# A change to a kernel

A Trainium2 kernel in Tile. Each change is traced through the code before it is run; then its result is given, and at the end why.

## The inputs

From the reference program:

~~~python
kernel_name = 'mk_prb_d1_jaxref_r2_013e1a'
_drawn_inputs = setup_inputs
def setup_inputs(seed: int=0):
    np.random.seed(seed)
    _w = jnp.asarray
    def _L0_attn_setup():
        import jax, jax.numpy as jnp
        import numpy as np
        H = 2048
        D = H // 4
        key = jax.random.key(seed)
        k1, k2, k3, k4, k5 = jax.random.split(key, 5)
        x = jax.random.normal(k1, (4, 2048, H), dtype=jnp.float32)
        s_in = 1.0 / np.sqrt(H)
        Wqkv = jax.random.normal(k2, (H, 3 * D), dtype=jnp.float32) * s_in
        bqkv = jax.random.normal(k3, (3 * D,), dtype=jnp.float32) * 0.01
        Wo = jax.random.normal(k4, (D, H), dtype=jnp.float32) * (1.0 / np.sqrt(D))
        bo = jax.random.normal(k5, (H,), dtype=jnp.float32) * 0.01
        return {'x': x, 'Wqkv': Wqkv, 'bqkv': bqkv, 'Wo': Wo, 'bo': bo}
    _L0_attn_in = _L0_attn_setup()
    def _L0_ffn_setup():
        import jax, jax.numpy as jnp
        import numpy as np
        IN_F = 2048
        OUT_F = 2048
        RANK = 8
        NUM_EXPERTS = 64
        TOP_K = 16
        ROUTER_DIM = 16
        ALPHA = 32
        SCALING = ALPHA / TOP_K
        BOTTLENECK = NUM_EXPERTS * RANK
        key = jax.random.key(seed)
        ks = jax.random.split(key, 5)
        x = jax.random.normal(ks[0], (4, 2048, IN_F), dtype=jnp.float32)
        bound_a = float(np.sqrt(6.0 / IN_F))
        A_w = jax.random.uniform(ks[1], (BOTTLENECK, IN_F), jnp.float32, -bound_a, bound_a)
        B_w = jax.random.normal(ks[2], (OUT_F, BOTTLENECK), dtype=jnp.float32) * 0.02
        Wq_w = jax.random.normal(ks[3], (ROUTER_DIM, IN_F), dtype=jnp.float32) * 0.02
        keys = jax.random.normal(ks[4], (NUM_EXPERTS, ROUTER_DIM), dtype=jnp.float32) * 0.01
        return {'x': x, 'A_w': A_w, 'B_w': B_w, 'Wq_w': Wq_w, 'keys': keys}
    _L0_ffn_in = _L0_ffn_setup()
    _d = {'L0_attn_x': _L0_attn_in['x'], 'L0_attn_Wqkv': _L0_attn_in['Wqkv'], 'L0_attn_bqkv': _L0_attn_in['bqkv'], 'L0_attn_Wo': _L0_attn_in['Wo'], 'L0_attn_bo': _L0_attn_in['bo'], 'L0_ffn_A_w': _L0_ffn_in['A_w'], 'L0_ffn_B_w': _L0_ffn_in['B_w'], 'L0_ffn_Wq_w': _L0_ffn_in['Wq_w'], 'L0_ffn_keys': _L0_ffn_in['keys']}
    _x0 = _d['L0_attn_x']
    _d['L0_attn_x'] = jax.random.normal(jax.random.fold_in(jax.random.key(seed), 1), (2, 2048, 2048), dtype=_x0.dtype)
    del _x0
    return _d
def setup_inputs(seed=0):
    import zlib
    import numpy as np
    out = dict(_drawn_inputs(seed))
    spreads = {}
    factors = {'L0_attn_bqkv': 5.802, 'L0_attn_bo': 5.737}
    for name, (base, spread) in spreads.items():
        noise = np.random.default_rng([zlib.crc32(name.encode()), seed]).standard_normal(out[name].shape)
        drawn = base * np.exp(spread * noise) if base else spread * noise
        out[name] = jnp.asarray(drawn.astype(out[name].dtype))
    for name, factor in factors.items():
        out[name] = (out[name] * factor).astype(out[name].dtype)
    return out
~~~

## The kernel

This version passes the check below. Parts that the changes do not touch are left out, as marked.

~~~python
from contextlib import ExitStack
import concourse.bass as bass
import concourse.tile as tile
from concourse import mybir
from concourse.masks import make_identity
from concourse._compat import with_exitstack
F32 = mybir.dt.float32
FR = mybir.dt.float32r
AF = mybir.ActivationFunctionType
ALU = mybir.AluOpType
AX = mybir.AxisListType
PSUM = bass.MemoryType.PSUM
DRAM = bass.MemoryType.DRAM
P = 128
C = 2048
NCH = C // P
D = 512
ND = D // P
NE = 64
RANK = 8
RD = 16
TOPK = 16
T = 512
NT = T // P
VH = (D + RD) // 2
EPS = 1e-5
SCALE = 1.0 / (512.0 ** 0.5)
LOW = -3.0e38
def raw(ap):
    return ap.bitcast(F32)
class Ring:
    def __init__(self, pool, *tags):
        self.pool, self.tags, self.n = pool, tags, 0
    def __call__(self, shape, dtype, name):
# ... lines 35 to 39 left out
        whole = self.pool.tile([shape[0], n], dtype, name=name, tag=t, bufs=1)
# ... lines 41 to 46 left out
PASSES = ((1, 0), (0, 1), (0, 0))
@with_exitstack
def attn_ffn_kernel(ctx: ExitStack, tc, x, xT, wq, wv, wob, bqk, bv, bo, keysT, out):
    nc = tc.nc
    NTOK = x.shape[0]
    SEQ = 2048
    NB = NTOK // T
    BPB = SEQ // T
    NK = SEQ // P
    HC = NCH // 2
    NFP = 6
    dram = ctx.enter_context(tc.tile_pool(name="scratch", bufs=1, space=DRAM))
    const = ctx.enter_context(tc.tile_pool(name="const", bufs=1))
    sb = ctx.enter_context(tc.tile_pool(name="sb", bufs=1))
    psum = ctx.enter_context(tc.tile_pool(name="psum", bufs=1, space=PSUM))
    def big(*js):
        return Ring(sb, *(f"B{j}" for j in js))
    def wide(*js):
        return Ring(sb, *(f"G{j}" for j in js))
    def half(*js):
        return Ring(sb, *(f"H{j}" for j in js))
    def mid(*js):
        return Ring(sb, *(f"h{j}" for j in js))
    order = [(f"B{j}", 1024) for j in range(37)] + [(f"G{j}", 17 * 64) for j in range(10)]
    order += [(f"h{j}", 9 * 64) for j in range(4)] + [(f"H{j}", 512) for j in range(9)]
    for tag, words in order:
        sb.tile([P, words], F32, name=f"slot{tag}", tag=tag, bufs=1)
    def acc():
        return psum.tile([P, T], F32, name="acc", tag="acc", bufs=7)
    def misc(shape=None):
        return psum.tile(shape or [P, T], F32, name="misc", tag="misc", bufs=1)
    ident = const.tile([P, P], F32, name="ident")
    make_identity(nc, ident)
    nhalf = const.tile([P, NT], F32, name="nhalf")
    nc.gpsimd.memset(nhalf, -0.5)
    last = {}
    def behind(*keys):
        ctx_ = ExitStack()
        for k in keys:
            ctx_.enter_context(tc.issue_after(last[k].ins))
        return ctx_
    def split_hi(hi, src):
        return nc.scalar.copy(hi, src)
    def split_lo(lo, src, hi, eng=None):
        return (eng or nc.vector).tensor_tensor(lo, src, raw(hi), ALU.subtract)
    def product(ps, st, mv, first, end):
        for n, (a_, b_) in enumerate(PASSES):
            last["pe"] = nc.tensor.matmul(
                ps, st(a_), mv(b_), start=first and n == 0, stop=end and n == 2
            )
    def scratch(name, n):
        return [dram.tile([P, 2, T], F32, name=f"{name}{j}") for j in range(n)]
    q_d, k_d = ([scratch(f"{c}_d{i}_", 2) for i in range(NB)] for c in "qk")
    qs_d = [scratch(f"qs_d{j}_", 4) for j in range(NB // 2)]
    kp_d = [
        [dram.tile([P, 2, n, 2, 2, P], F32, name=f"kp_d{kb}_{s}") for s, n in enumerate((2, 2, 2, 1))]
# ... lines 103 to 105 left out
    oz_d = [dram.tile([2, ND, P, T], F32, name=f"oz_d{i}") for i in range(NB)]
    sq_d = [[dram.tile([P, HC * P], F32, name=f"sq_d{k}_{fp}") for fp in range(NFP)] for k in range(4)]
    sv_d = [[dram.tile([P, HC // 2, VH], F32, name=f"sv_d{k}_{g}") for g in range(2)] for k in range(4)]
    tw_d = [[dram.tile([P, 2, 2, T], F32, name=f"tw_d{p}_{kk}") for kk in range(ND)] for p in range(2)]
    def oz_at(i, kind, c):
        return oz_d[i][c // 2, 2 * kind + c % 2]
    pending = []
    def store(dst, src):
        pending.append((dst, src))
    def flush():
        for dst, src in pending:
            last["store"] = nc.sync.dma_start(dst, src)
        pending.clear()
# ... lines 119 to 131 left out
    bv_sb = const.tile([P, ND], F32, name="bv_sb")
    kblk = const.tile([P, NT, NE], F32, name="kblk")
    bqk_sb = const.tile([P, 2 * ND], F32, name="bqk_sb")
    def constants():
        nc.sync.dma_start(bqk_sb, bqk)
        nc.sync.dma_start(bv_sb, bv)
        nc.gpsimd.memset(kblk, 0.0)
        for t in range(NT):
            nc.sync.dma_start(kblk[32 * t : 32 * t + RD, t, :], keysT)
    def rstd(dst, var, n):
        ve = const.tile([P, NT], F32, name="ve", bufs=2)
        nc.vector.tensor_scalar(ve[:, :n], var, EPS, None, ALU.add)
        nc.gpsimd.tensor_tensor(dst, ve[:, :n], nhalf[:, :n], ALU.pow)
    def row_stats(mv, xs, parts, st):
        for xt in xs:
            for h in range(xt.shape[1] // 512):
                nc.vector.bn_stats(st[:, parts, :], xt[:, h * 512 : (h + 1) * 512])
                parts += 1
        if parts == 4:
            nc.vector.bn_aggr(mv, st)
        return parts
    def stats_steps(i, r, cols, out):
        v, tiles = {}, {}
        per = C // cols
        def load(k):
            if k < NT * per:
                t, c = divmod(k, per)
                tiles[k] = r([P, cols], F32, "xs")
                r0 = i * T + t * P
                with behind("hi"):
                    nc.scalar.dma_start(tiles[k], x[r0 : r0 + P, c * cols : (c + 1) * cols])
        def rows(k):
            t, c = divmod(k, per)
            if k == 0:
                v["mv"] = const.tile([P, NT, 2], F32, name="mv", bufs=2)
                for n in range(len(r.tags) - 2):
                    load(n)
            if c == 0:
                v["st"] = const.tile([P, 4, 6], F32, name="st6", bufs=2)
                v["parts"] = 0
            load(k + len(r.tags) - 2)
            v["parts"] = row_stats(v["mv"][:, t, :], [tiles[k]], v["parts"], v["st"])
        def chain():
            mr = v["mr"] = const.tile([P, 2, NT], F32, name="mr", bufs=2)
            nc.vector.tensor_copy(mr[:, 0, :], v["mv"][:, :, 0])
            rstd(mr[:, 1, :], v["mv"][:, :, 1], NT)
        def spread_out():
            pt = misc([2 * NT, P])
            nc.tensor.transpose(pt, v["mr"].rearrange("p a t -> p (a t)"), ident)
            ts = const.tile([2 * NT, P], F32, name="ts", bufs=1)
            nc.scalar.copy(ts, pt)
            sd = dram.tile([2 * NT, P], F32, name=f"sd{i}")
# ... lines 184 to 192 left out
    def norm(i, mb):
        xn = []
        for c in range(NCH):
            xc = r_xc([P, T], F32, "xc")
            nc.sync.dma_start(xc, xT[c * P : (c + 1) * P, i * T : (i + 1) * T])
            nc.vector.tensor_tensor(xc, xc, mb[:, 0, :], ALU.subtract)
            nc.vector.tensor_tensor(xc, xc, mb[:, 1, :], ALU.mult)
            xh = r_xh([P, 2, T], FR, "xh")
            split_hi(xh[:, 0, :], xc)
            split_lo(xh[:, 1, :], xc, xh[:, 0, :])
            xn.append(xh)
        return xn
    def weights(src, shape, eng=None, queue=None, ring=None):
        ws = (ring or r_ws)([P, *shape], F32, "ws")
        issued = (queue or nc.sync).dma_start(ws, src)
        if queue is None:
            last["sp"] = issued
        wh = r_wh([P, 2, *shape], FR, "wh")
        last["hi"] = split_hi(wh[:, 0], ws)
        last["dve"] = split_lo(wh[:, 1], ws, wh[:, 0], eng)
        return wh
    def values_out(i, t, h, r, qr, ps, u=None):
        n0 = RD if h == 0 else 0
        at = 0 if h == 0 else VH - RD
        vs = r([P, 2, VH], FR, "vs")
        if u is None:
            v = ps
            if h == 0:
                nc.scalar.copy(qr[:, t, :RD], ps[:, :RD])
        else:
            v = raw(vs[:, 1, :])
            nc.vector.tensor_tensor(v[:, n0:], ps[:, n0:VH], u[:, n0:], ALU.add)
        last["ev"] = split_hi(vs[:, 0, n0:], v[:, n0:VH])
        split_lo(vs[:, 1, n0:], v[:, n0:VH], vs[:, 0, n0:])
        store(v_d[i][t][:, :, at : at + VH - n0], raw(vs[:, :, n0:]))
    def wv_piece(h, c2, eng=None, queue=None, ring=None):
        ch, cc = divmod(2 * c2, HC)
        return weights(wv[h, ch, :, cc : cc + 2, :], [2, VH], eng, queue, ring)
    def router_in():
        qr = const.tile([P, NT, 32], F32, name="qr", bufs=1)
        nc.gpsimd.memset(qr, 0.0)
        return qr
    def values(i, xn, steps):
        qr = router_in()
# ... lines 237 to 256 left out
    def first_block():
        xs0 = [r_xs, r_xs, r_xs] + [big(j) for j in range(16, 21)]
        xn = [r_xh([P, 2, T], FR, "xh") for c in range(NCH)]
        rows, mv = {}, const.tile([P, NT, 2], F32, name="mv", bufs=2)
        rs = const.tile([P, NT], F32, name="rs")
        nm = const.tile([P, NT], F32, name="nm")
        def load(t, cols):
            rows[t] = [xs0[2 * t + c]([P, 1024], F32, "xs") for c in range(2)]
            for c in range(2):
                for h in range(1024 // cols):
                    a = h * cols
                    (nc.scalar if t == 0 and c else nc.sync).dma_start(
                        rows[t][c][:, a : a + cols],
                        x[t * P : (t + 1) * P, c * 1024 + a : c * 1024 + a + cols],
                    )
        def normal(t):
            st = const.tile([P, 4, 6], F32, name="st6", bufs=2)
            row_stats(mv[:, t, :], rows[t], 0, st)
            last["nm"] = nc.vector.tensor_scalar(nm[:, t : t + 1], mv[:, t, 0:1], -1.0, None, ALU.mult)
            rstd(rs[:, t : t + 1], mv[:, t, 1:2], 1)
        def scale(t):
            for n in range(4):
                c, h = divmod(n, 2)
                v = rows[t][c][:, h * 512 : (h + 1) * 512]
                if n < 3:
                    last["row"] = nc.vector.tensor_scalar(
                        v, v, mv[:, t, 0:1], rs[:, t : t + 1], ALU.subtract, ALU.mult
                    )
                else:
                    nc.scalar.activation(v, v, AF.Identity, bias=nm[:, t : t + 1])
                    last["mul"] = nc.scalar.mul(v, v, rs[:, t : t + 1])
        def turn(t, g0=0, g1=NCH // 4):
            sl = slice(t * P, (t + 1) * P)
            for g in range(g0, g1):
                pt = acc()
                for j in range(4):
                    c = 4 * g + j
                    k = (c % 8) * P
                    nc.tensor.transpose(pt[:, j * P : (j + 1) * P], rows[t][c // 8][:, k : k + P], ident)
                for part in range(2):
                    for j in range(4):
                        hi, lo = (xn[4 * g + j][:, a, sl] for a in range(2))
                        pj = pt[:, j * P : (j + 1) * P]
                        if part == 0:
                            split_hi(hi, pj)
                        else:
                            last["row"] = split_lo(lo, pj, hi)
        r_w0 = Ring(sb, "h0", "h1", "h2", "h3", "B25", "B26", "B32", "B33")
        def mul(ps, wh, t, c2):
            sl = slice(t * P, (t + 1) * P)
            for cc in range(2):
                c = 2 * c2 + cc
                product(
                    ps[:, :VH], lambda a: xn[c][:, a, sl], lambda b: wh[:, b, cc, :],
                    c == 0, c == NCH - 1,
                )
# ... lines 313 to 322 left out
        def pieces(n):
            with behind("row", "nm", "mul"):
                while len(wh) < n:
                    eng = nc.gpsimd if 2 <= len(wh) < 5 else None
                    wh.append(wv_piece(0, len(wh), eng, ring=r_w0))
        pieces(1)
        turn(0, 0, 2)
        pieces(3)
        turn(0, 2, 4)
        pieces(5)
        load(1, 1024)
        ps = [acc() for t in range(NT)]
        for t in range(NT):
            if t + 1 < NT:
                with behind("row"):
                    normal(t + 1)
            if t == 0:
                pieces(6)
                load(2, 1024)
            for c2 in range(N2):
                if t + 1 < NT and c2 == 2:
# ... lines 344 to 348 left out
                if t + 1 < NT and c2 == 6:
                    with behind("pe"):
                        turn(t + 1)
                mul(ps[t], wh[c2], t, c2)
        qr = router_in()
        for t in range(NT):
            with behind("row"):
                values_out(0, t, 0, r_ev, qr, ps[t])
        flush()
        ps = [acc() for t in range(NT)]
        for c2 in range(N2):
            w = wv_piece(1, c2)
            for t in range(NT):
                mul(ps[t], w, t, c2)
        for t in range(NT):
            values_out(0, t, 1, r_ev, qr, ps[t])
        return xn, qr
    def router(qr):
        pt = misc([P, P])
        nc.tensor.transpose(pt, qr.rearrange("p t r -> p (t r)"), ident)
        qT = r_qT([P, P], F32, "qT")
        nc.scalar.copy(qT, pt)
        return qT
    def choose(qT):
# ... lines 373 to 377 left out
        sc = r_sc([P, NT, NE], F32, "sc")
        nc.scalar.copy(sc, psc)
        wk = r_wk([P, NT, NE], F32, "wk")
        m8 = const.tile([P, NT, 2, 8], F32, name="m8")
# ... lines 382 to 389 left out
        nc.scalar.activation(sc, sc, AF.Exp)
        nc.vector.scalar_tensor_tensor(wk, wk, LOW, sc, ALU.is_equal, ALU.mult)
        sm = const.tile([P, NT], F32, name="sm")
        nc.vector.tensor_reduce(sm, wk, AX.X, ALU.add)
        nc.vector.reciprocal(sm, sm)
        nc.vector.tensor_scalar(sm, sm, 2.0, None, ALU.mult)
        nc.vector.tensor_tensor(
            wk, wk, sm.unsqueeze(2).to_broadcast([P, NT, NE]), ALU.mult
        )
        return wk
    def gates(i, wk):
# ... lines 401 to 407 left out
        gd = dram.tile([NE, RANK, T], F32, name=f"gd{i}")
# ... lines 409 to 414 left out
    def gate(gf, n):
        g = r_g([P, T], F32, "g")
        nc.sync.dma_start(g, gf[n * P : (n + 1) * P, :])
        return g
    def feature_out(i, f, ps, gx, u=None):
        kind, n = divmod(f, ND)
        if kind < 2:
# ... lines 422 to 428 left out
        else:
# ... lines 430 to 435 left out
            store(oz_at(i, 0, n), zt)
    def ftile(i, f, xn, gx, then=None):
        ps = acc()
        kind, dc = divmod(f, ND)
# ... lines 440 to 459 left out
    def four_sums(w00, w01, w10, w11, dst):
        tt = nc.gpsimd.tensor_tensor
        tt(w11, w10, w11, ALU.add)
        tt(w10, w00, w10, ALU.subtract)
        tt(w00, w11, w00, ALU.subtract)
        tt(w01, w01, w00, ALU.subtract)
        with behind("store"):
            for k, w in enumerate((w11, w00, w10, w01)):
                nc.sync.dma_start(dst(k), w)
    def value_sums_in(m):
        w = {}
        for fh in range(2):
            for ch in range(2):
                w[fh, ch] = r_ws([P, 2, VH], F32, "ws")
                nc.sync.dma_start(w[fh, ch], wv[fh, ch, :, 2 * m : 2 * m + 2, :])
        return w
    def value_sums(m, w):
        four_sums(
            w[0, 0], w[0, 1], w[1, 0], w[1, 1],
            lambda k: sv_d[k][m // 2][:, 2 * (m % 2) : 2 * (m % 2) + 2, :],
        )
    PHASES = ("P1", "P2", "P6", "P5", "P3", "P7", "P4")
    WHERE = {"P1": (0, 0), "P2": (0, 1), "P4": (1, 1), "P5": 0, "P6": 1, "P7": 2, "P3": 3}
    GROUPS = ((10, 11, 12, 13), (16, 17, 18, 19), (20, 21, 0, 1), (2, 3, 4, 5))
    T_SLOTS = (14, 15, 30, 31, 22, 23, 24, 36, 34, 35, 32, 33)
    PAIRS = range(1, NB // 2)
    NCP = HC // 2
    xg, tsp, gfs, stat_steps = {}, {}, {}, {}
    ITEMS = {
# ... lines 489 to 516 left out
        def load(cp):
            t = big(group[cp])([P, 2, T], F32, "xq")
            c0 = (ch * HC + 2 * cp) * P
            i = 2 * j + a
            nc.sync.dma_start(
                t, xT[c0 : c0 + 2 * P, i * T : (i + 1) * T].rearrange("(k p) t -> p k t", p=P)
            )
            xg[j, ch, a, cp] = t
        def norm(cp):
            t, mb = xg[j, ch, a, cp], mbs[2 * j + a]
            nc.vector.tensor_tensor(t, t, mb[:, 0:1, :].to_broadcast([P, 2, T]), ALU.subtract)
            nc.vector.tensor_tensor(t, t, mb[:, 1:2, :].to_broadcast([P, 2, T]), ALU.mult)
# ... lines 529 to 532 left out
    def split_steps(j, ph, ch, a):
        def one(cp):
            t = xg[j, ch, a, cp]
            hi, lo = (r_t([P, 2, T], FR, "t") for k in range(2))
            split_hi(hi, t)
            split_lo(lo, t, hi)
            tsp[j, ph, cp] = hi, lo
        return [lambda cp=cp: one(cp) for cp in range(NCP)]
    def sum_steps(j, eng, to, x0, x1, op):
        def one(cp):
            eng.tensor_tensor(xg[(j, *to, cp)], xg[(j, *x0, cp)], xg[(j, *x1, cp)], op)
        return [lambda cp=cp: one(cp) for cp in range(NCP)]
    def mixed(*lists):
        n = max(map(len, lists))
        return [
            st for k in range(n) for ls in lists
            for st in ls[k * len(ls) // n : (k + 1) * len(ls) // n]
        ]
# ... lines 551 to 601 left out
                x_steps(j + 1, *b00)[1][2:], split_steps(j + 1, "P1", *b00)[:2],
            ) + mixed(split_steps(j + 1, "P1", *b00)[2:], x_steps(j + 1, *b10)[1][2:])
# ... lines 604 to 611 left out
    XU, YU, XV, YV = {}, {}, {}, {}
    def phase_out(j, ph, it, ps, qr, gx):
        i0, i1 = 2 * j, 2 * j + 1
        if it == "V":
            t_of = [(t, p[:, :VH]) for t, p in enumerate(ps)]
            X_, Y_ = XV, YV
# ... lines 618 to 632 left out
        def result(i, h, n, p, u):
            if it == "V":
                values_out(i, n, h, r_vs, qr, p, u)
            else:
                feature_out(i, ND * (n // 2) + 2 * h + n % 2, p, gx, u)
# ... lines 638 to 661 left out
        ops = [tsp[j, ph, cp] for cp in range(NCP)]
        qr, gx = None, {}
# ... lines 664 to 709 left out
    QO = ("P1", "P7", "P2", "P6", "P4", "P5", "P3")
    NPAIR = NB // 2
    NKS = NK // 2
# ... lines 713 to 721 left out
    MADE = ("P1", "P2", "P4", "P5", "P7", "P6", "P3")
    def key_steps(kb, d):
        v = {}
        def load():
            for h in range(2):
                v[h] = ks["R"]([P, T], F32, "kr")
                nc.sync.dma_start(v[h], k_d[kb][h][:, d, :])
        def quad(a, h):
            return v[h].rearrange("p (m a k) -> p a m k", m=2, a=2)[:, a]
        outs = []
        def out(n=2):
            for k in range(min(n, len(outs))):
                nc.sync.dma_start(*outs.pop(0))
# ... lines 735 to 762 left out
    KEYS = {}
    def key_list(a, b, more=True):
        for k in range(a, b + 1):
            if k not in KEYS:
                KEYS[k] = key_steps(k // 2, k % 2)
        steps = [KEYS[a][0]] if a == 0 else []
        for k in range(a, b):
            ops = list(KEYS[k][1])
            if k + 1 < b or more:
                ops.insert(3, KEYS[k + 1][0])
            steps += ops
        return steps
    def query_steps(j, ring, ds=(0, 1)):
# ... lines 776 to 778 left out
            def load():
                for h in range(2):
                    for t in range(2):
                        v[h, t] = ring([P, T], F32, "qs")
                        nc.sync.dma_start(v[h, t], q_d[2 * j + t][h][:, d, :])
            def sums():
                tt(v[1, 1], v[1, 1], v[0, 1], ALU.subtract)
                tt(v[0, 1], v[0, 1], v[0, 0], ALU.subtract)
                tt(v[0, 0], v[1, 1], v[0, 0], ALU.add)
                tt(v[1, 0], v[1, 0], v[0, 0], ALU.subtract)
            def out():
                for k, at in enumerate(((0, 1), (0, 0), (1, 1), (1, 0))):
                    nc.sync.dma_start(qs_d[j][k][:, d, :], v[at])
            return [load, sums, out]
        return [st for d in ds for st in steps(d)]
    def query_load(j, n, ring=None):
        step = QO[n]
        h, t = {"P1": (0, 0), "P2": (1, 0), "P3": (1, 1)}.get(step, (0, 0))
        src = q_d[2 * j + t][h]
        if step in ("P4", "P5", "P6", "P7"):
# ... lines 799 to 806 left out
    def query_split(j, n):
        hl, at = qop[j, QO[n]]
        hi, lo = hl or [r_qt([P, 2, T], FR, "qt") for k in range(2)]
        split_hi(hi, at)
        split_lo(lo, at, hi)
        qop[j, QO[n]] = hi, lo
    def key_load(i):
        if 2 * i >= NPAIR * NKS * 7:
            return
        t = r_kt([P, 2, 2, 2, P], FR, "kt")
        for o in range(2):
            k, step = seq[2 * i + o]
            j, m = divmod(k, NKS)
            kb = j // 2 * BPB + m // 2
            n = MADE.index(step)
            last["sp"] = nc.sync.dma_start(raw(t[:, o]), kp_d[kb][n // 2][:, :, n % 2, m % 2])
            kop[2 * i + o] = t[:, o]
    xn, qr = first_block()
    tile_of = lambda fp, fh: ND * (fp // 2) + 2 * fh + fp % 2
    for i in range(2):
# ... lines 827 to 829 left out
        nxt, gx, held, vsum = None, {}, {}, None
# ... lines 831 to 845 left out
        for k, (fp, fh, summed) in enumerate(order):
# ... lines 847 to 867 left out
            if k >= 8 and i:
                split_steps(1, "P1", 0, 0)[k - 8]()
            if fh == 1 and summed:
                flat = lambda w: w.rearrange("p k f -> p (k f)")
                four_sums(*(flat(w) for w in held[0] + held[1]), lambda n: sq_d[n][fp])
            if fh == 1 and vsum:
                value_sums(*vsum)
                vsum = None
        xn = nxt
    r_ph = wide(0, 1, 2, 3, 4, 5)
# ... lines 878 to 880 left out
    r_xv = wide(6)
    r_yv = mid(2, 3)
    r_vs = mid(0, 1)
    r_ev = big(27, 28, 29, 9)
    fetch(0)
# ... lines 886 to 897 left out
    flush()
    free = [f"B{j}" for j in (*T_SLOTS[3:], 27, 28, 29, 9, 6, 7, 8)] + ["G7", "G8", "G6"]
    r_M = half(0, 1)
    r_mt = half(2)
    r_mq = half(3)
    r_mbc = half(4, 5)
    r_L = half(6)
    r_rl = half(7)
    r_ot = half(8)
    r_oo = mid(0, 1, 2)
    r_ll = mid(3)
    r_tp = mid(0, 1, 2, 3)
    r_ph = wide(0, 1, 2)
    r_vt = wide(3, 4, 5, 9)
    ks = {"R": mid(0, 1, 2, 3), "st": wide(0, 1, 2), "n": 2}
    S, tag_of, mbc, pt_, M, L, av, rl_, vt_, lsum = {}, {}, {}, {}, {}, {}, {}, {}, {}, {}
    ones = mid(2)([P, P], F32, "ones")
    nc.vector.memset(ones, 1.0)
    onesr = const.tile([P, P], FR, name="onesr")
    nc.scalar.copy(onesr, ones)
    NQ = T // 32
    mr32 = const.tile([P, 32], F32, name="mr32")
    with behind("dve"):
        nc.vector.memset(mr32, 0.0)
    mrT = const.tile([P, 32], F32, name="mrT")
    mhl = const.tile([32 + NQ, 32], FR, name="mhl")
    with behind("dve"):
        nc.vector.memset(raw(mhl), 0.0)
    pick = const.tile([32 + NQ, NQ], F32, name="pick")
    with behind("dve"):
        nc.vector.tensor_tensor(
            pick, ident[: 32 + NQ, :NQ], ident[: 32 + NQ, 32 : 32 + NQ], ALU.add
        )
    def unit(blk, m):
        t = free.pop(0)
        tag_of[blk, m] = t
        S[blk, m] = Ring(sb, t)([P, 2, T], F32, "sp")
        return S[blk, m]
    def greatest(blk, m, a):
        u = S[blk, m]
        if m:
            nc.vector.tensor_tensor(M[blk], M[blk], u[:, a, :], ALU.max)
        elif blk in M:
            M[blk] = r_M([P, T], F32, "M")
            nc.vector.tensor_tensor(M[blk], u[:, 0, :], u[:, 1, :], ALU.max)
        else:
            M[blk] = None
    bank, later = {}, []
    def seed(k):
        b = bank["U"] = acc()
        if k < 3:
            nc.tensor.matmul(b, bank["k"], bank["q"], start=True, stop=True)
        nc.scalar.copy(b, bank["P1"])
    def score(g):
        k, step = seq[g]
        j, m = divmod(k, NKS)
        b0, b1 = 2 * j, 2 * j + 1
        more = step not in ("P1", "P7")
        if step == "P6":
            bank["U0"] = bank["U"]
        name = {"P2": "P1", "P4": "P7", "P6": "U0", "P5": "U0", "P3": "U0"}.get(step, step)
        if not more:
            bank[step] = acc()
        ps = bank[name]
        st, mv = kop.pop(g), qop[j, step]
        for d in range(2):
            for i, (a, c) in enumerate(PASSES):
                last["pe"] = nc.tensor.matmul(
                    ps, st[:, d, a, :], mv[c][:, d, :],
                    start=not more and d == 0 and i == 0, stop=d == 1 and i == 2,
                    skip_group_check=more,
                )
        tt, copy = nc.vector.tensor_tensor, nc.scalar.copy
        if later:
            greatest(*later.pop())
        if step == "P1":
            bank["k"], bank["q"] = st[:, 0, 0, :], mv[0][:, 0, :]
            if k < NKS:
                seed(k)
        elif step == "P7":
            copy(unit(b1, m)[:, 1, :], ps)
        elif step == "P2":
            copy(unit(b0, m)[:, 0, :], ps)
            later.append((b0, m, 0))
        elif step == "P6":
            copy(S[b0, m][:, 1, :], ps)
        elif step == "P4":
            tt(S[b0, m][:, 1, :], S[b0, m][:, 1, :], ps, ALU.add)
            greatest(b0, m, 1)
        elif step == "P5":
            tt(S[b1, m][:, 1, :], S[b1, m][:, 1, :], ps, ALU.add)
            greatest(b1, m, 1)
        elif step == "P3":
            copy(S[b1, m][:, 0, :], ps)
            later.append((b1, m, 0))
            if NKS <= k + 1 < NPAIR * NKS:
                seed(k + 1)
    def maxes(blk):
        mt = r_mt([P, T], F32, "mt")
        nc.vector.transpose(mt, M[blk])
        nc.vector.tensor_reduce(
            mr32[:, :NQ], mt.rearrange("p (a i) -> p a i", i=32), AX.X, ALU.max
        )
        nc.vector.transpose(mrT, mr32)
        m16 = const.tile([NQ, 32], F32, name="m16", bufs=2)
        nc.vector.tensor_tensor(m16, mrT[:NQ], mrT[32 : 32 + NQ], ALU.max)
        nc.vector.tensor_tensor(m16, m16, mrT[64 : 64 + NQ], ALU.max)
        nc.vector.tensor_tensor(m16, m16, mrT[96 : 96 + NQ], ALU.max)
        nc.vector.tensor_copy(mhl[:NQ], m16)
        nc.vector.tensor_tensor(mhl[32 : 32 + NQ], m16, raw(mhl[:NQ]), ALU.subtract)
        mq = r_mq([32 + NQ, NQ, 32], FR, "mq")
        last["mq"] = nc.vector.tensor_tensor(
            mq,
            raw(mhl).unsqueeze(1).to_broadcast([32 + NQ, NQ, 32]),
            pick.unsqueeze(2).to_broadcast([32 + NQ, NQ, 32]),
            ALU.mult,
        )
        M[blk] = mq
    def spread(blk):
        pm = misc()
        nc.tensor.matmul(
            pm, onesr[: 32 + NQ], M[blk].rearrange("p a i -> p (a i)"), start=True, stop=True
        )
        mbc[blk] = r_mbc([P, T], F32, "mbc")
        nc.scalar.copy(mbc[blk], pm)
    blocks = range(NB)
    def soft(c):
        if c >= NB * NK:
            return
        blk, k = blocks[c // NK], c % NK
        u = S[blk, k // 2]
        if k % 2 == 0:
            nc.vector.tensor_tensor(
                u, u, mbc[blk].unsqueeze(1).to_broadcast([P, 2, T]), ALU.subtract
            )
            nc.scalar.activation(u, u, AF.Exp, scale=SCALE)
        e = u[:, k % 2, :]
        ph = r_ph([P, 2, T], FR, "ph")
        split_hi(ph[:, 0, :], e)
        split_lo(ph[:, 1, :], e, ph[:, 0, :])
        pt_[c] = ph
        if k == 1:
            L[blk] = r_L([P, T], F32, "L")
            nc.vector.tensor_tensor(L[blk], u[:, 0, :], e, ALU.add)
        elif k > 1:
            nc.vector.tensor_tensor(L[blk], L[blk], e, ALU.add)
        if k % 2:
            free.append(tag_of[blk, k // 2])
        if k == NK - 1:
            lh, ll = r_ot([P, T], FR, "ls"), r_ll([P, T], FR, "ls")
            split_hi(lh, L[blk])
            split_lo(ll, L[blk], lh)
            lsum[blk] = lh, ll
    def load_v(c):
        if c >= NB * NK:
            return
        blk, k = blocks[c // NK], c % NK
        vt = vt_[c] = r_vt([P, 2, D], FR, "vt")
        last["sp"] = nc.sync.dma_start(raw(vt), v_d[blk // BPB * BPB + k // NT][k % NT])
    def weigh(n):
        c, d = divmod(n, ND)
        blk, k = blocks[c // NK], c % NK
        if d == 0:
            load_v(c + 3)
            soft(c + 2)
        if k == 0:
            av[blk, d] = acc()
        vt, ph = vt_[c], pt_[c]
        product(
            av[blk, d], lambda a: vt[:, a, d * P : (d + 1) * P], lambda b: ph[:, b, :],
            k == 0, k == NK - 1,
        )
        if k == NK - 2 and d == 2:
            lh, ll = lsum[blk]
            with behind("pe"):
                pl = misc()
                nc.tensor.matmul(pl, onesr, ll, start=True, stop=False)
                nc.tensor.matmul(pl, onesr, lh, start=False, stop=True)
            rl_[blk] = r_rl([P, T], F32, "rl")
            nc.vector.reciprocal(rl_[blk], pl)
        if k == NK - 1 and d == ND - 1:
            for d in range(ND):
                ot = r_oo([P, T], F32, "ot")
                nc.vector.tensor_tensor(ot, av[blk, d], rl_[blk], ALU.mult)
                nc.scalar.activation(ot, ot, AF.Identity, bias=bv_sb[:, d : d + 1])
                nc.sync.dma_start(oz_at(blk, 1, d), ot)
    STEPS = ("P1", "P2", "P6", "P5", "P3", "P7", "P4")
    TH = 256
    NH = T // TH
    NA = TH // P
    tw, S_, U, xo, bo_bc = {}, {}, {}, {}, {}
    X = {}
    def combos(p, kk):
        v = {}
        tt = nc.vector.tensor_tensor
        def load():
            for h in range(2):
                for c in range(2):
                    v[h, c] = r_tp([P, T], F32, "tp")
                    nc.sync.dma_start(v[h, c], wob[:, h * ND + kk, 2 * p + c, :])
        def sums():
            tt(v[0, 0], v[0, 1], v[0, 0], ALU.subtract)
            tt(v[0, 1], v[1, 1], v[0, 1], ALU.subtract)
            tt(v[1, 1], v[1, 1], v[0, 0], ALU.subtract)
            tt(v[1, 0], v[1, 1], v[1, 0], ALU.subtract)
        def out():
            for at, (a, b) in zip(((0, 0), (1, 1), (1, 0), (0, 1)), ((0, 0), (0, 1), (1, 0), (1, 1))):
                nc.sync.dma_start(tw_d[p][kk][:, a, b, :], v[at])
        return [load, sums, out]
    def moving(p, step, kk):
        small = p == 1 and (2 * STEPS.index(step) + kk // 2) % 4 > 1
        def load():
            n = 2 * p
            if small:
                ws = tw[p, step, kk] = [r_wo1([P, T], F32, "wo") for k in range(2)]
            else:
                ws = tw[p, step, kk] = r_wo([P, 2, T], F32, "wo")
                ws = [ws[:, k, :] for k in range(2)] if step not in ("P1", "P2", "P3") else ws
            if step in ("P1", "P2", "P3"):
                k0, c = {"P1": (kk, n), "P2": (ND + kk, n), "P3": (ND + kk, n + 1)}[step]
                if small:
                    for k in range(2):
                        nc.sync.dma_start(ws[k], wob[:, k0 + k, c, :])
                else:
                    nc.sync.dma_start(ws, wob[:, k0 : k0 + 2, c, :])
            else:
                a, b = {"P5": (0, 0), "P6": (0, 1), "P4": (1, 0), "P7": (1, 1)}[step]
                for k in range(2):
                    nc.sync.dma_start(ws[k], tw_d[p][kk + k][:, a, b, :])
        def split():
            ws = tw[p, step, kk]
            hi, lo = (r_tm[STEPS.index(step)]([P, 2, T], FR, "wb") for k in range(2))
            if small:
                for k in range(2):
                    split_hi(hi[:, k, :], ws[k])
                    split_lo(lo[:, k, :], ws[k], hi[:, k, :])
            else:
                split_hi(hi, ws)
                split_lo(lo, ws, hi)
            for k in range(2):
                tw[p, step, kk + k] = hi[:, k, :], lo[:, k, :]
        return load, split
    def load_x(g):
        j, h = divmod(g, NH)
        for a, b in ((0, 0), (0, 1), (1, 0), (1, 1)):
            t = r_x([P, ND, TH], F32, "xz")
            nc.sync.dma_start(
                t, oz_d[2 * j + a][b, :, :, h * TH : (h + 1) * TH].rearrange("k p t -> p k t")
            )
            X[g, a, b] = t
    def sums(q, step):
        g = q % (NB // 2 * NH)
        x = {(a, b): X[g, a, b] for a in range(2) for b in range(2)}
        if step == "P2":
            X[g, "S1"] = r_x([P, ND, TH], F32, "xz")
            nc.vector.tensor_tensor(X[g, "S1"], x[1, 0], x[1, 1], ALU.add)
        if step == "P6":
            nc.vector.tensor_tensor(x[1, 0], x[0, 0], x[1, 0], ALU.subtract)
            nc.vector.tensor_tensor(x[0, 0], X[g, "S1"], x[0, 0], ALU.subtract)
        if step == "P3":
            nc.vector.tensor_tensor(x[0, 1], x[0, 1], x[0, 0], ALU.subtract)
    def split(q, step):
        g = q % (NB // 2 * NH)
        src = {
            "P1": (0, 0), "P2": (0, 1), "P6": (0, 0), "P3": (0, 1), "P7": (1, 0), "P4": (1, 1),
        }.get(step)
        src = X[(g, *src)] if src else X[g, "S1"]
        hi, lo = (r_s([P, ND, TH], FR, "s") for a in range(2))
        split_hi(hi, src)
        split_lo(lo, src, hi)
        S_[q, step] = (hi, lo)
    def load_bo(p):
        t = r_bo([P, 2, T], F32, "bo_bc")
        nc.sync.dma_start(
            t.rearrange("p a t -> p (a t)"), bo[:, 2 * p * T : (2 * p + 2) * T].to_broadcast([P, 2 * T])
        )
        for c in range(2):
            bo_bc[p, c] = t[:, c, :]
    def rows(q, t, a):
        j, h = divmod(q % (NB // 2 * NH), NH)
        r0 = (2 * j + a) * T + h * TH + t * P
        return slice(r0, r0 + P)
    def cols(q, c):
        n = 2 * (q // (NB // 2 * NH)) + c
        return slice(n * T, (n + 1) * T)
    def residual(q, t, a, c):
        xs = r_xo([P, T], F32, "xo")
        nc.sync.dma_start(xs, x[rows(q, t, a), cols(q, c)])
        nc.gpsimd.tensor_tensor(xs, xs, bo_bc[q // (NB // 2 * NH), c], ALU.add)
        xo[q, t, a, c] = xs
    def finish(q, t, a, c, ps, op=ALU.add):
        xs = xo[q, t, a, c]
        nc.vector.tensor_tensor(xs, xs, ps, op)
        nc.sync.dma_start(out[rows(q, t, a), cols(q, c)], xs)
    def multiply(q, step, t, ps=None):
        p = q // (NB // 2 * NH)
        sl = slice(t * P, (t + 1) * P)
        more = ps is not None
        ps = ps if more else acc()
# ... lines 1197 to 1205 left out
    def combine(q, step, t, ps):
# ... lines 1207 to 1213 left out
        if step == "P2":
            finish(q, t, 0, 0, ps)
        elif step == "P6":
            nc.vector.tensor_tensor(u, u, ps, ALU.add)
        elif step == "P5":
            if t == 0:
                uv[1] = r_u([P, NA, T], F32, "u")
            v = uv[1][:, t, :]
            nc.vector.tensor_tensor(v, u, ps, ALU.add)
            for a in range(2):
                nc.gpsimd.tensor_tensor(xo[q, t, a, 1], xo[q, t, a, 1], v, ALU.add)
        elif step == "P3":
            finish(q, t, 0, 1, ps)
        elif step == "P7":
            nc.vector.tensor_tensor(u, u, ps, ALU.add)
            nc.gpsimd.tensor_tensor(xo[q, t, 1, 0], xo[q, t, 1, 0], u, ALU.add)
            finish(q, t, 1, 1, ps)
        elif step == "P4":
            finish(q, t, 1, 0, ps, ALU.subtract)
    NG = NB // 2 * NH
    uv = {}
    jobs = [(q, step) for q in range(2 * NG) for step in STEPS]
    def ahead(n):
        if n >= len(jobs):
            return
        q, step = jobs[n]
        if step == "P1":
            load_x(q % NG)
        sums(q, step)
        if step != "P6" or q == 0:
            if step == "P5" and q:
                split(q, "P6")
            split(q, step)
    NG1 = NKS * 7
    NW = 2 * NK * ND
    total = NPAIR * NG1
    begin = [NG1 * (j + 1) + (9 if j in (0, NPAIR - 1) else 5) for j in range(NPAIR)]
    side = {}
    def deal(g, steps, every=1):
        for k, st in enumerate(steps):
            side.setdefault(g + k * every, []).append(st)
    def keys(k, g, load):
        first, steps = key_steps(k // 2, k % 2)
        deal(load, [first])
        deal(g, steps)
    def spaced(g, steps):
        for k, st in enumerate(steps):
            deal(g + (0, 3, 4)[k % 3] + 5 * (k // 3), [st])
    for n in range(3):
        keys(8 + n, 5 + 14 * n, 14 * n)
    def small_ring():
        ks.update(R=mid(0, 1), st=mid(2, 3), n=1)
    r_qs = wide(3, 4, 5, 9)
    for g, st in zip((2, 6, 8, 12, 16, 18), query_steps(1, r_qs)):
        deal(g, [st])
    deal(NG1 + 2, [small_ring])
    for n, g in (
        (11, NG1 + 6), (12, NG1 + 18), (13, NG1 + 48), (14, 2 * NG1 + 9), (15, 2 * NG1 + 19)
    ):
        keys(n, g, g - 2)
    spaced(NG1 + 36, query_steps(2, r_tp))
    spaced(2 * NG1 + 35, query_steps(3, r_tp))
    slots = [2 * NG1 + 45, 2 * NG1 + 50] + [3 * NG1 + k for k in (7, 12, 17, 22, 38, 43)]
    for k, g in enumerate(slots):
        spaced(g, combos(k // ND, k % ND))
    for j in range(1, NPAIR):
        loads, splits = (
            [lambda j=j, n=n, f=f: f(j, n) for n in range(7)] for f in (query_load, query_split)
        )
        for n in range(7):
            g = NG1 * j - (14, 7, 5, 4, 3, 2, 1)[n]
            if j > 1:
                deal(g, [loads[n], splits[n]], (5, 3)[n > 0])
            else:
                g = (44, 49, 51, 52, 53, 54, 55)[n]
                if n < 4:
                    deal(30 + 4 * n, [lambda n=n: query_load(1, n, r_qs)])
                else:
                    deal(g, [loads[n]])
                deal(g if n < 4 else g + 4, [splits[n]])
    deal(begin[0] - 8, [lambda c=c: load_v(c) for c in range(3)])
    deal(begin[0] - 3, [lambda c=c: soft(c) for c in range(2)])
    done = 0
    for g in range(begin[-1]):
        if g < total:
            score(g)
            if g % 2:
                key_load(g // 2 + 4)
        j, n = divmod(g, NG1)
        for st in side.get(g, []):
            with behind("sp"):
                st()
        if j and j <= NPAIR:
            if n == 2:
                maxes(2 * j - 1)
            if n in (1, 4):
                with behind("pe"):
                    spread(2 * j - 2 + n // 4)
        if n == NG1 - 2 and j < NPAIR:
            maxes(2 * j)
        for i in range(NPAIR - 1):
            if begin[i] <= g < begin[i + 1]:
                to = NW * i + NW * (g + 1 - begin[i]) // (begin[i + 1] - begin[i])
                while done < to:
                    weigh(done)
                    done += 1
    kt_, qt_ = list(r_kt.tags), list(r_qt.tags)
    a_, b_ = ([tag_of[blk, m] for m in range(NKS)] for blk in blocks[-2:])
    sp_ = [t for t in free if t not in a_]
    ph_, vt2_ = list(r_ph.tags), list(r_vt.tags)
    assert len(sp_) == 3
    def slots_of(*tags):
        return Ring(sb, *tags)
    r_wo = slots_of(*kt_[:2])
    r_wo1 = mid(0, 1, 2, 3)
    r_x = slots_of(*a_[:6])
    r_s = slots_of(*kt_[2:], *sp_[:2], a_[6])
    r_u = slots_of(a_[7], *b_[:2])
    r_bo = slots_of(sp_[2], vt2_[3])
    slots = [*qt_, *b_[2:], *ph_, *vt2_[:3]]
    r_tm = [slots_of(*slots[4 * n : 4 * n + 4]) for n in range(len(STEPS))]
    r_xo = half(0, 1, 2, 3, 4, 5, 6, 7)
    half_of = {}
    while done < NW * NPAIR:
        weigh(done)
        done += 1
        c, d = divmod(done - NW * (NPAIR - 1), ND)
        if d == 0 and 1 <= c <= 18:
            k, part = (c - 1) // 2, (c - 1) % 2
            if part == 0:
                if k < 8:
                    half_of[k] = moving(0, STEPS[k // 2], 2 * (k % 2))
                    with behind("sp"):
                        half_of[k][0]()
            elif k:
# ... lines 1349 to 1359 left out
        bank = {}
        for n, step in enumerate(STEPS):
# ... lines 1362 to 1384 left out
def kernel(**inputs):
# ... lines 1386 to 1416 left out
    args = [nc.dram_tensor(k, v.shape, mybir.dt.from_np(v.dtype), kind="ExternalInput").ap() for k, v in data.items()]
    args.append(nc.dram_tensor("out_y", (ntok, C), F32, kind="ExternalOutput").ap())
# ... lines 1419 to 1423 left out
~~~

## The check

Each version is built for the chip and then run in the instruction-level simulator with its race detector on. The run must end, and the outputs must be finite and agree with the reference within bounds. A version can fail by a data race, a semaphore race, a deadlock, NaN or inf, wrong values, a read of memory that it has not written, or a refusal by the build. The simulator fills memory that was never written with NaN and refuses most reads of bytes that still belong to an earlier tile. Tile gives a tile its slot at its first write; tiles of one tag take their slots in the order in which the code first writes them, while other ready work may be reordered; a deadlock over slots is found when the kernel is built. The race detector takes semaphore waits and drains, with what follows from them, as order. Queue order serves between TensorE's matmuls and transposes, except in the row-tile case below; on another engine it does not order a compute instruction's write after an earlier compute instruction's read, whatever the distance. It also counts as data races, when nothing orders them, two engines on one PSUM bank and 32-partition quadrant, reads included; two matmuls from different row tiles of one tiling mode into one bank and quadrant; and two Pool instructions in which different Q7 cores both read or both write the same 16 partitions, the cores being counted from each operand's start partition. A wait on an engine's compute instruction covers its earlier compute instructions. Most reads of SBUF or PSUM bytes last written under another tensor's name are refused, padding included.

## Change 1, to the kernel above

~~~diff
--- before.py
+++ after.py
@@ -71,8 +71,12 @@
     order += [(f"h{j}", 9 * 64) for j in range(4)] + [(f"H{j}", 512) for j in range(9)]
     for tag, words in order:
         sb.tile([P, words], F32, name=f"slot{tag}", tag=tag, bufs=1)
-    def acc():
-        return psum.tile([P, T], F32, name="acc", tag="acc", bufs=7)
+    banks = list(range(7))
+    def acc(n=None):
+        if n is None:
+            n = banks.pop(0)
+            banks.append(n)
+        return psum.tile([P, T], F32, name="acc", tag=f"acc{n}", bufs=1)
     def misc(shape=None):
         return psum.tile(shape or [P, T], F32, name="misc", tag="misc", bufs=1)
     ident = const.tile([P, P], F32, name="ident")
@@ -288,7 +292,7 @@
         def turn(t, g0=0, g1=NCH // 4):
             sl = slice(t * P, (t + 1) * P)
             for g in range(g0, g1):
-                pt = acc()
+                pt = acc(g % 3)
                 for j in range(4):
                     c = 4 * g + j
                     k = (c % 8) * P
@@ -331,7 +335,7 @@
         turn(0, 2, 4)
         pieces(5)
         load(1, 1024)
-        ps = [acc() for t in range(NT)]
+        ps = [acc(3 + t) for t in range(NT)]
         for t in range(NT):
             if t + 1 < NT:
                 with behind("row"):
@@ -355,7 +359,8 @@
             with behind("row"):
                 values_out(0, t, 0, r_ev, qr, ps[t])
         flush()
-        ps = [acc() for t in range(NT)]
+        ps = [acc(t) for t in range(NT)]
+        banks[:] = 4, 5, 6, 0, 1, 2, 3
         for c2 in range(N2):
             w = wv_piece(1, c2)
             for t in range(NT):
@@ -904,7 +909,8 @@
     r_L = half(6)
     r_rl = half(7)
     r_ot = half(8)
-    r_oo = mid(0, 1, 2)
+    r_oo = mid(0, 1, 2, 3)
+    ot_ = {}
     r_ll = mid(3)
     r_tp = mid(0, 1, 2, 3)
     r_ph = wide(0, 1, 2)
@@ -944,10 +950,10 @@
             M[blk] = None
     bank, later = {}, []
     def seed(k):
-        b = bank["U"] = acc()
-        if k < 3:
+        b = bank["U"] = acc(5 - 4 * (k < NKS and k % 2))
+        if k < 2:
             nc.tensor.matmul(b, bank["k"], bank["q"], start=True, stop=True)
-        nc.scalar.copy(b, bank["P1"])
+        last["copy"] = nc.scalar.copy(b, bank["P1"])
     def score(g):
         k, step = seq[g]
         j, m = divmod(k, NKS)
@@ -957,7 +963,7 @@
             bank["U0"] = bank["U"]
         name = {"P2": "P1", "P4": "P7", "P6": "U0", "P5": "U0", "P3": "U0"}.get(step, step)
         if not more:
-            bank[step] = acc()
+            bank[step] = acc((4 if step == "P1" else 6) - 4 * (k < NKS and k % 2))
         ps = bank[name]
         st, mv = kop.pop(g), qop[j, step]
         for d in range(2):
@@ -967,7 +973,10 @@
                     start=not more and d == 0 and i == 0, stop=d == 1 and i == 2,
                     skip_group_check=more,
                 )
-        tt, copy = nc.vector.tensor_tensor, nc.scalar.copy
+        def tt(*ops):
+            last["add"] = nc.vector.tensor_tensor(*ops)
+        def copy(*ops):
+            last["copy"] = nc.scalar.copy(*ops)
         if later:
             greatest(*later.pop())
         if step == "P1":
@@ -1021,16 +1030,23 @@
         mbc[blk] = r_mbc([P, T], F32, "mbc")
         nc.scalar.copy(mbc[blk], pm)
     blocks = range(NB)
-    def soft(c):
+    def soft(c, part=None):
         if c >= NB * NK:
+            return
+        if part is None:
+            for part in range(3):
+                soft(c, part)
             return
         blk, k = blocks[c // NK], c % NK
         u = S[blk, k // 2]
-        if k % 2 == 0:
+        if part == 0 and k % 2 == 0:
             nc.vector.tensor_tensor(
                 u, u, mbc[blk].unsqueeze(1).to_broadcast([P, 2, T]), ALU.subtract
             )
+        if part == 1 and k % 2 == 0:
             nc.scalar.activation(u, u, AF.Exp, scale=SCALE)
+        if part < 2:
+            return
         e = u[:, k % 2, :]
         ph = r_ph([P, 2, T], FR, "ph")
         split_hi(ph[:, 0, :], e)
@@ -1059,15 +1075,16 @@
         blk, k = blocks[c // NK], c % NK
         if d == 0:
             load_v(c + 3)
-            soft(c + 2)
+        if d < 3:
+            soft(c + 2, d)
         if k == 0:
-            av[blk, d] = acc()
+            av[blk, d] = acc(d)
         vt, ph = vt_[c], pt_[c]
         product(
             av[blk, d], lambda a: vt[:, a, d * P : (d + 1) * P], lambda b: ph[:, b, :],
             k == 0, k == NK - 1,
         )
-        if k == NK - 2 and d == 2:
+        if k == NK - 1 and d == 1:
             lh, ll = lsum[blk]
             with behind("pe"):
                 pl = misc()
@@ -1075,12 +1092,15 @@
                 nc.tensor.matmul(pl, onesr, lh, start=False, stop=True)
             rl_[blk] = r_rl([P, T], F32, "rl")
             nc.vector.reciprocal(rl_[blk], pl)
-        if k == NK - 1 and d == ND - 1:
-            for d in range(ND):
-                ot = r_oo([P, T], F32, "ot")
-                nc.vector.tensor_tensor(ot, av[blk, d], rl_[blk], ALU.mult)
-                nc.scalar.activation(ot, ot, AF.Identity, bias=bv_sb[:, d : d + 1])
-                nc.sync.dma_start(oz_at(blk, 1, d), ot)
+        if k == NK - 1:
+            ot = ot_[blk, d] = r_oo([P, T], F32, "ot")
+            nc.scalar.copy(ot, av[blk, d])
+            if d == ND - 1:
+                for d in range(ND):
+                    ot = ot_[blk, d]
+                    nc.vector.tensor_tensor(ot, ot, rl_[blk], ALU.mult)
+                    nc.scalar.activation(ot, ot, AF.Identity, bias=bv_sb[:, d : d + 1])
+                    nc.sync.dma_start(oz_at(blk, 1, d), ot)
     STEPS = ("P1", "P2", "P6", "P5", "P3", "P7", "P4")
     TH = 256
     NH = T // TH
@@ -1247,7 +1267,7 @@
     NG1 = NKS * 7
     NW = 2 * NK * ND
     total = NPAIR * NG1
-    begin = [NG1 * (j + 1) + (9 if j in (0, NPAIR - 1) else 5) for j in range(NPAIR)]
+    begin = [NG1 * (j + 1) + (9 if j in (0, NPAIR - 1) else 6) for j in range(NPAIR)]
     side = {}
     def deal(g, steps, every=1):
         for k, st in enumerate(steps):
@@ -1294,19 +1314,22 @@
     deal(begin[0] - 8, [lambda c=c: load_v(c) for c in range(3)])
     deal(begin[0] - 3, [lambda c=c: soft(c) for c in range(2)])
     done = 0
+    last["add"] = last["dve"]
     for g in range(begin[-1]):
         if g < total:
             score(g)
             if g % 2:
                 key_load(g // 2 + 4)
+        elif later:
+            greatest(*later.pop())
         j, n = divmod(g, NG1)
         for st in side.get(g, []):
-            with behind("sp"):
+            with behind("sp", "copy", "add"):
                 st()
         if j and j <= NPAIR:
             if n == 2:
                 maxes(2 * j - 1)
-            if n in (1, 4):
+            if n in (2, 4):
                 with behind("pe"):
                     spread(2 * j - 2 + n // 4)
         if n == NG1 - 2 and j < NPAIR:
~~~

### Trace

1. The hunks in order.
- `acc(n=None)`: the one tag "acc" with seven buffers becomes seven tags acc0..acc6 with one buffer each. A Python list `banks` rotates when no n is given.
- `turn`: banks 0..2.
- First half of `first_block`: ps in banks 3..6. Second half: banks 0..3, then `banks[:] = 4, 5, 6, 0, 1, 2, 3`.
- `r_oo` gains h3, and there is a new dict `ot_`.
- `seed`: bank 5 or 1, with the bit-setting matmul for k < 2 instead of k < 3.
- `score`: P1 in bank 4 or 0, P7 in bank 6 or 2. `last["add"]` and `last["copy"]` are recorded.
- `soft` is cut into three parts. `weigh` calls them at d = 0, 1, 2 and uses banks 0..3. The row-sum matmuls move to k=15, d=1. av is copied out by ScalarE at each d.
- `begin` for j=1,2 moves from +5 to +6.
- Main loop: `later` is popped past `total`, side steps get more edges, and the first `spread` moves from n=1 to n=2.

2. PSUM space. Seven one-bank tags plus misc make 8 banks of 2 KiB, which is all of PSUM. A tile is 512 fp32, one bank. Fits.

3. `first_block`. `turn` takes g=0..3, banks 0,1,2,0, while products fill 3..6, so they are disjoint. In the second half, banks 0..2 were last read by the splits of `turn`, and bank 3 by `values_out(0, 0, ...)`, both earlier in code. The next rotating call takes 4, then 5 and 6, evacuated by the same loop. Each new tile waits only on earlier code. Closed.

4. Does `seed` with `k < 2` leave has_written bits clear? ScalarE seeds the bank, then P6, P5 and P3 accumulate with start=False. The Trainium skill's PSUM page says ScalarE writes do not touch the bits and that a matmul adds only where the bit is set. k=0: bank 5, and the start=True matmul sets 512 columns on all four quadrants. k=1: bank 1, likewise. k=2: bank 5 again, bits still set. k=3: bank 1. k=7: bank 1. k>=8: `k < NKS and k % 2` is False, so bank 5. Nothing else in this phase opens a group in bank 5. `weigh` uses bank 1 only from g=65, after the last bank-1 unit. Two seeding matmuls cover both banks.

5. Can P1, U and P7 of neighbouring k collide? The construction of `seq` is left out. `seed(k + 1)` at P3 copies `bank["P1"]`, so from k=7 on P1(k+1) must stand before P3(k). P1(8) is bank 4 while k=7 uses 0, 1, 2. For k=9, bank 4 is reused after P2(8) was copied out, bank 5 after P3(8) is copied (the seed call follows that copy), and bank 6 after P4(8). All readers come earlier in code. `U0` is taken at P6, before `bank["U"]` changes. Closed.

6. Banks 0..3 of `weigh` against 4..6 of `score`: disjoint. av[blk, d] is read by `nc.scalar.copy(ot, av[blk, d])` at k=15, before the next block's `acc(d)` at k=0.

7. Parts of `soft`. Weigh c calls subtract at d=0, Exp at d=1, splits at d=2 for c+2. `pt_[c+2]` is first read at weigh c+2, so it exists. An odd k returns from parts 0 and 1 and reads the u already exponentiated for the even k. The side call without a part runs all three. `lsum` is made at local n=54 and read at n=61. Closed.

8. Does `free.pop(0)` meet an empty list, now that tags return at d=2? It starts with 9+7+3=19 tags, and pair 0 takes 16. k=8 leaves 1. Side soft(1) at g=63 gives 2, and k=9 takes both by about g=65. With L=53, the next frees are n=6 at g=67 and n=14 at g=71; k=10 pops at about 71 and 72, with score before weigh, so 67 serves 71 and 71 serves 72. Middle: k=17 at 120/121 needs frees 16 and 17, at g=114 and 117. Last: k=31 at 218/219 needs frees 44 and 45, at 214 and 217. Never empty with P7 and P2 second and third in a unit, as `QO` suggests.

9. h0..h3 are shared by ot, ll, `r_tp` and key rings. Does a side tile cut into an ot now alive from d=0 to d=3? The ot spans: i=0 (b=65, L=53) gives g=90..91 and 116..117; i=1 (b=118, L=56) gives 144..145 and 172..173; i=2 (b=174, L=59) gives 202..203 and 231..232. ll on h3 lives 87..90, 114..117, 142..145, 170..173, 199..202, 228..232. Side users: queries 92..101 and 147..156; combos 157..166, 175..194, 206..215; key loads 0, 14, 28, 60, 72, 102, 119, 129. `key_steps` is partly left out, but two R slots and loads 119 and 129 suggest about eight steps, so key 13 ends near 112. None falls inside a span. ot[3] takes h3 at d=3, after ll's read at d=1.

10. At n=2, `maxes(2 * j - 1)` now stands before `spread(2 * j - 2)`, and `r_mq` is the single slot H3. The new mq write needs the old mq released, whose reader, the spread matmul, comes later in code. Is that a cycle? The matmul needs `M[2j-2]` (written at n=54 of the former pair), `onesr`, misc and an edge to an earlier "pe" matmul. None needs the new mq. The DVE write waits for its slot while the ready PE matmul goes ahead. First-write order within the tag stays old, new. No cycle, though this is the tightest place.

11. Is mbc made before its first soft? Block 2: n=120 at g=115, spread at 114. Block 4: n=120 at g=170, spread at 170, ahead of weigh in that iteration. Block 6: 229 against 226. The shift of `begin` serves exactly this. mbc's two slots: mbc[1]'s last read is near g=111, mbc[3] is written at 116. Closed.

12. `elif later` at g=224 adds the last maximum for block 7 before `maxes(7)` at 226. S is still live then.

13. The keys "copy" (set by seed in score(0)), "add" (from "dve") and "sp" exist before the first `behind`. Edges point to earlier instructions only. New ScalarE operands are PSUM to SBUF fp32, which is legal.

14. Nothing printed fails. The riskiest accesses are the mq slot of step 10, closed by the spread matmul depending only on the old mq, and the bits in banks 5 and 1, closed by `if k < 2` with the parity banks. The unseen `seq` and `key_steps` leave some doubt. The forecast is a pass.

Verdict before the run: it passes the check (chance of passing: 81 in 100).

### Result

The version passed the check.

## Why change 1 passed

A near version deadlocked:

~~~text
DeadlockException: Deadlock detected!
Tile qr_2220 (needed by I-2221, InstMemset from kernel.py::237) is waiting for a slot of tag 'qr' (without tag= or offset=, a tile's tag is its name) of pool 'const' (bufs=1); all of that tag's slots are held by qr_873.
Tile acc_570 (needed by I-571, InstMatmult from kernel.py::299) is waiting for a slot of tag 'acc4' of pool 'psum' (bufs=1); all of that tag's slots are held by acc_446.
Tile wh_901 (needed by I-902, InstTensorCopy from kernel.py::93) is waiting for a slot of tag 'G0' of pool 'sb' (bufs=1); all of that tag's slots are held by wh_367.
[cut]
~~~

From that version to this one:

~~~diff
--- before.py
+++ after.py
@@ -293,5 +293,5 @@
             sl = slice(t * P, (t + 1) * P)
             for g in range(g0, g1):
-                pt = acc()
+                pt = acc(g % 3)
                 for j in range(4):
                     c = 4 * g + j
@@ -336,5 +336,5 @@
         pieces(5)
         load(1, 1024)
-        ps = [acc() for t in range(NT)]
+        ps = [acc(3 + t) for t in range(NT)]
         for t in range(NT):
             if t + 1 < NT:
@@ -360,5 +360,6 @@
                 values_out(0, t, 0, r_ev, qr, ps[t])
         flush()
-        ps = [acc() for t in range(NT)]
+        ps = [acc(t) for t in range(NT)]
+        banks[:] = 4, 5, 6, 0, 1, 2, 3
         for c2 in range(N2):
             w = wv_piece(1, c2)
@@ -1320,4 +1321,6 @@
             if g % 2:
                 key_load(g // 2 + 4)
+        elif later:
+            greatest(*later.pop())
         j, n = divmod(g, NG1)
         for st in side.get(g, []):
~~~

The easiest place to break is `first_block`: product tiles stay open while `turn` takes four more transpose tiles per row tile. Splitting the seven-buffer tag into seven one-buffer tags means that a call needs its own bank free; any other free bank is no help.

In the near version every call in `first_block` is `acc()`. The calls go:
- `turn(0, 0, 2)` takes 0, 1.
- `turn(0, 2, 4)` takes 2, 3.
- `ps` takes 4, 5, 6, 0.
- `turn(1)` takes 1, 2, 3, 4.

So its last group asks for `acc4`, which `ps[0]` holds. This fits "acc_570 ... waiting for a slot of tag 'acc4'", held by acc_446, likely `ps[0]`. That tile is read out only in `values_out`, whose `split_lo` on VectorE sits under `behind("row")`. It therefore follows the last row instruction of the later turns, which need `acc4`. The cycle is closed. The `qr` and `G0` lines are likely the stall's wake.

Here `pt = acc(g % 3)` keeps transposes in banks 0 to 2 and `ps = [acc(3 + t) for t in range(NT)]` keeps products in 3 to 6. A transpose tile waits only for splits of an earlier group. The rule, one slot per tag and a wait for its holder, comes from the code's `bufs=1` and the message.

On a chip. No chip run of this version is shown, and a pass in the simulator leaves that open.

The trace in hindsight. The forecast was right. Step 3 decided it: "banks 0,1,2,0, while products fill 3..6, so they are disjoint", closed by "Each new tile waits only on earlier code", the property the near version loses. It did not mention the `behind("row")` edge that makes a shared bank fatal. Step 14 ranked the `mq` slot and the bits as riskiest, and not this place. The recounted `weigh` spans, 53, 56 and 59, and the frees in steps 8 and 9 agree. Steps 5 and 8 rested on the left-out `seq`, and step 9 guessed "about eight steps" for keys. The pass settles, for the simulator, the doubts about `mq` order, empty `free` and shared h slots.

To carry over. When a tag with several buffers is split into one-buffer tags chosen by rotation, list the tag of each call while long-lived tiles are open, and check that no call lands on a tile whose last read is ordered after that call's own work.
